# A change to a kernel

A Trainium2 kernel in Tile for eight cores. Each change is traced through the code before it is run; then its result is given, and at the end why.

## The inputs

From the reference program:

~~~python
kernel_name = 'mk_sandwich_d1_jaxref_r8_2f93e9'
_drawn_inputs = setup_float32
def setup_float32(seed: int=0):
    np.random.seed(seed)
    _w = jnp.asarray
    def _L0_attn_setup():
        import math
        import jax, jax.numpy as jnp
        import numpy as np
        N_HEAD = 16
        key = jax.random.key(0)
        k1, k2, k3, k4 = jax.random.split(key, 4)
        B, T, C, R = (4, 256, 128, 64)
        std = 0.02
        return {'hidden_states': jax.random.normal(k1, (B, T, C), dtype=jnp.float32), 'W_basis': jax.random.normal(k2, (R, C), dtype=jnp.float32) * std, 'W_v': jax.random.normal(k3, (C, C), dtype=jnp.float32) * std, 'b_v': jnp.zeros((C,), dtype=jnp.float32), 'W_o': jax.random.normal(k4, (C, C), dtype=jnp.float32) * std, 'b_o': jnp.zeros((C,), dtype=jnp.float32)}
    _L0_attn_in = _L0_attn_setup()
    def _L0_ffn_setup():
        import jax, jax.numpy as jnp
        import numpy as np
        D_IN, D_HID = (128, 512)
        def _ternary(key, shape):
            return jax.random.randint(key, shape, -1, 2).astype(jnp.float32)
        def _tlin(x, w, s):
            return jnp.einsum('bsi,oi->bso', x, w) * s
        key = jax.random.key(0)
        ks = jax.random.split(key, 12)
        inv = lambda fan: 1.0 / np.sqrt(fan).astype(np.float32)
        return {'x': jax.random.normal(ks[0], (4, 256, D_IN), dtype=jnp.float32), 'w1_w': _ternary(ks[1], (D_HID, D_IN)), 'w1_s': jax.random.uniform(ks[2], (D_HID,), dtype=jnp.float32) * inv(D_IN), 'w2_w': _ternary(ks[3], (D_HID, D_IN)), 'w2_s': jax.random.uniform(ks[4], (D_HID,), dtype=jnp.float32) * inv(D_IN), 'h1_w': _ternary(ks[5], (D_HID, D_HID)), 'h1_s': jax.random.uniform(ks[6], (D_HID,), dtype=jnp.float32) * inv(D_HID), 'h2_w': _ternary(ks[7], (D_HID, D_HID)), 'h2_s': jax.random.uniform(ks[8], (D_HID,), dtype=jnp.float32) * inv(D_HID), 'w3_w': _ternary(ks[9], (D_IN, D_HID)), 'w3_s': jax.random.uniform(ks[10], (D_IN,), dtype=jnp.float32) * inv(D_HID)}
    _L0_ffn_in = _L0_ffn_setup()
    _d = {'L0_attn_hidden_states': _L0_attn_in['hidden_states'], 'L0_attn_W_basis': _L0_attn_in['W_basis'], 'L0_attn_W_v': _L0_attn_in['W_v'], 'L0_attn_b_v': _L0_attn_in['b_v'], 'L0_attn_W_o': _L0_attn_in['W_o'], 'L0_attn_b_o': _L0_attn_in['b_o'], 'L0_ffn_w1_w': _L0_ffn_in['w1_w'], 'L0_ffn_w1_s': _L0_ffn_in['w1_s'], 'L0_ffn_w2_w': _L0_ffn_in['w2_w'], 'L0_ffn_w2_s': _L0_ffn_in['w2_s'], 'L0_ffn_h1_w': _L0_ffn_in['h1_w'], 'L0_ffn_h1_s': _L0_ffn_in['h1_s'], 'L0_ffn_h2_w': _L0_ffn_in['h2_w'], 'L0_ffn_h2_s': _L0_ffn_in['h2_s'], 'L0_ffn_w3_w': _L0_ffn_in['w3_w'], 'L0_ffn_w3_s': _L0_ffn_in['w3_s']}
    _x0 = _d['L0_attn_hidden_states']
    _d['L0_attn_hidden_states'] = jax.random.normal(jax.random.fold_in(jax.random.key(0), 1), (8, 1024, 128), dtype=_x0.dtype)
    del _x0
    return _d
def setup_float32(seed=0):
    import zlib
    import numpy as np
    out = dict(_drawn_inputs(seed))
    spreads = {'L0_attn_b_v': (0.0, 0.1), 'L0_attn_b_o': (0.0, 0.1)}
    factors = {}
    for name, (base, spread) in spreads.items():
        noise = np.random.default_rng([zlib.crc32(name.encode()), seed]).standard_normal(out[name].shape)
        drawn = base * np.exp(spread * noise) if base else spread * noise
        out[name] = jnp.asarray(drawn.astype(out[name].dtype))
    for name, factor in factors.items():
        out[name] = (out[name] * factor).astype(out[name].dtype)
    return out
def setup_inputs():
    return {k: jnp.asarray(v).astype(jnp.bfloat16) for k, v in setup_float32(0).items()}
~~~

## The kernel

This version passes the check below.

~~~python
import math
from contextlib import ExitStack
import concourse.bass as bass
import concourse.tile as tile
from concourse import mybir
from concourse.libnrt import PhysicalAddress, get_dma_mask_from_physical, logical_to_physical_core_id
BF = mybir.dt.bfloat16
F32 = mybir.dt.float32
I32 = mybir.dt.int32
ACT = mybir.ActivationFunctionType
ALU = mybir.AluOpType
AX = mybir.AxisListType
ENG = mybir.EngineType
EPS = 1e-5
NEG = -1e30
SAFE_SUM = 1e7
PIECES = [(0, 4), (4, 6), (6, 7), (7, 8)]
def input_shard_spec():
    rank = ("core_a", "core_b", "hbm")
    spec = {"L0_attn_hidden_states": (rank, None, None)}
    for nm in ("h1", "h2"):
        spec[f"L0_ffn_{nm}_w"] = (rank[1:], rank[0])
        spec[f"L0_ffn_{nm}_s"] = (rank[1:],)
    for nm in ("w1", "w2"):
        spec[f"L0_ffn_{nm}_w"] = (rank[1:], None)
        spec[f"L0_ffn_{nm}_s"] = (rank[1:],)
    return spec
def kernel(tc, ins, outs):
    nc = tc.nc
    x = ins["L0_attn_hidden_states"]
    out = outs[0]
    w = {k[3:]: v for k, v in ins.items()}
    with ExitStack() as es:
        const = es.enter_context(tc.tile_pool(name="const", bufs=1))
        work = es.enter_context(tc.tile_pool(name="work", bufs=4))
        small = es.enter_context(tc.tile_pool(name="small", bufs=8))
        psp = es.enter_context(tc.tile_pool(name="psp", bufs=8, space=bass.MemoryType.PSUM))
        dram = es.enter_context(tc.tile_pool(name="dram", bufs=1, space=bass.MemoryType.DRAM))
        es.enter_context(tc.manual_schedule(engines={ENG.PE, ENG.Activation, ENG.DVE, ENG.Pool, ENG.SP}))
        nc.scalar.preload_act_table_set("natural_log_exp_and_others")
        def bank(nm, shape, dt=F32):
            return psp.tile(shape, dt, name=nm, tag="ps")
        x_sb = const.tile([128, 8, 128], BF, name="x_sb")
        xv = x[0].rearrange("(t p) c -> p t c", p=128)
        wb = const.tile([64, 128], BF, name="wb")
        wo = const.tile([128, 128], BF, name="wo")
        wv = const.tile([128, 128], BF, name="wv")
        hn = const.tile([128, 2, 256], BF, name="hn")
        wn = const.tile([128, 2, 128], BF, name="wn")
        w3n = const.tile([128, 512], BF, name="w3n")
        scl = const.tile([128, 4], BF, name="scl")
        vec = {}
        def load_vec(nm):
            vb = const.tile([128, 1], BF, name="vb_" + nm)
            nc.sync.dma_start(out=vb[:], in_=w[nm][:].rearrange("(p t) -> p t", t=1))
            vec[nm] = vb
        nc.sync.dma_start(out=x_sb[:, 0:4, :], in_=xv[:, 0:4, :])
        nc.sync.dma_start(out=wv[:], in_=w["attn_W_v"][:, :])
        nc.sync.dma_start(out=wo[:], in_=w["attn_W_o"][:, :])
        nc.sync.dma_start(out=wb[:], in_=w["attn_W_basis"][:, :])
        nc.sync.dma_start(out=x_sb[:, 4:8, :], in_=xv[:, 4:8, :])
        load_vec("attn_b_v")
        load_vec("attn_b_o")
        for i, nm in enumerate(("ffn_h1", "ffn_h2", "ffn_w1", "ffn_w2")):
            nc.sync.dma_start(out=scl[:, i:i + 1], in_=w[nm + "_s"][:].rearrange("(p t) -> p t", t=1))
            nc.sync.dma_start(out=hn[:, i, :] if i < 2 else wn[:, i - 2, :], in_=w[nm + "_w"][:, :])
        load_vec("ffn_w3_s")
        nc.sync.dma_start(out=w3n[:], in_=w["ffn_w3_w"][:, :])
        mine = const.tile([128, 640], BF, name="mine")
        wall = const.tile([128, 8, 640], BF, name="wall")
        half = nc.scalar.partition_id() // 4
        recvs = [dram.tile([8, (b - a) * 128, 128], BF, name=f"recv{a}") for a, b in PIECES]
        cc = es.enter_context(tc.collective(replica_groups=[list(range(8))], shared_outs=[wall[:]] + [r[:] for r in recvs], sems=1 + len(PIECES)))
        warm = const.tile([128, 512], BF, name="warm")
        nc.vector.memset(warm[:], 0.0)
        ones = const.tile([128, 128], BF, name="ones")
        nc.vector.memset(ones[:], 1.0)
        neg = const.tile([128, 128], BF, name="neg")
        nc.vector.memset(neg[:], -1.0 / 128)
        epst = const.tile([128, 1], F32, name="epst")
        nc.vector.memset(epst[:], EPS)
        mhalf = const.tile([128, 2], F32, name="mhalf")
        nc.vector.memset(mhalf[:], -0.5)
        onef = const.tile([128, 1], F32, name="onef")
        nc.vector.memset(onef[:], 1.0)
        ident = const.tile([128, 128], BF, name="ident")
        nc.gpsimd.affine_select(out=ident[:], in_=ones[:], pattern=[[-1, 128]], compare_op=ALU.is_equal,
                                fill=0.0, base=0, channel_multiplier=1)
        cent = const.tile([128, 128], BF, name="cent")
        nc.gpsimd.affine_select(out=cent[:], in_=neg[:], pattern=[[-1, 128]], compare_op=ALU.not_equal,
                                fill=1.0 - 1.0 / 128, base=0, channel_multiplier=1)
        va = const.tile([128, 8, 130], BF, name="va")
        nc.gpsimd.memset(va[:, :, 128:129], 1.0)
        wps = bank("warmps", [128, 512])
        def keep_warm(n, cols=512):
            for _ in range(n):
                nc.tensor.matmul(wps[:, 0:cols], lhsT=warm[:, 0:128], rhs=warm[:, 0:cols], start=True, stop=True)
        keep_warm(5)
        xT = const.tile([128, 1024], BF, name="xT")
        LT = const.tile([64, 1024], BF, name="LT")
        mv0 = const.tile([128, 8, 2], F32, name="mv0")
        rs0 = const.tile([128, 8], F32, name="rs0")
        lvw = const.tile([128, 192], BF, name="lvw")
        tps = [None, None]
        def x_transpose(c):
            tps[c] = bank("tps", [128, 512], BF)
            for u in range(4):
                nc.tensor.transpose(tps[c][:, u * 128:(u + 1) * 128], x_sb[:, c * 4 + u, :], ident[:])
        def x_stats(t0, t1):
            sts = []
            for t in range(t0, t1):
                st = small.tile([128, 6], F32, name="st0")
                nc.vector.bn_stats(out=st[:], in_=x_sb[:, t, :])
                sts.append(st)
            for t in range(t0, t1):
                nc.vector.bn_aggr(out=mv0[:, t, :], in_=sts[t - t0][:])
        def x_rstd(c):
            d = rs0[:, c * 4:c * 4 + 4]
            nc.scalar.activation(out=d, in_=mv0[:, c * 4:c * 4 + 4, 1], func=ACT.Ln, bias=epst[:])
            nc.scalar.activation(out=d, in_=d, func=ACT.Exp, scale=-0.5)
        x_transpose(0)
        x_stats(0, 4)
        junk = const.tile([128, 128], BF, name="junk")
        nm = const.tile([128, 1], F32, name="negm")
        nc.scalar.activation(out=junk[:], in_=wv[:], func=ACT.Copy, scale=-1.0 / 128, accum_out=nm[:])
        wvc = const.tile([128, 128], BF, name="wvc")
        nc.scalar.activation(out=wvc[:], in_=wv[:], func=ACT.Identity, bias=nm[:])
        aps = bank("aps", [128, 512])
        nc.tensor.matmul(aps[:, 0:128], lhsT=wo[:], rhs=cent[:], start=True, stop=True)
        woT = const.tile([128, 128], BF, name="woT")
        nc.scalar.copy(woT[:], aps[:, 0:128])
        nc.scalar.copy(xT[:, 0:512], tps[0][:])
        wbps = bank("wbps", [128, 512])
        nc.tensor.matmul(wbps[:, 0:64], lhsT=wb[:], rhs=ident[0:64, 0:64], start=True, stop=True)
        wbT = const.tile([128, 64], BF, name="wbT")
        nc.vector.tensor_copy(wbT[:], wbps[:, 0:64])
        keep_warm(1, 256)
        nc.tensor.matmul(aps[:, 128:256], lhsT=wvc[:], rhs=woT[:], start=True, stop=True)
        nc.scalar.copy(lvw[:, 64:192], aps[:, 128:256])
        nc.tensor.matmul(wbps[:, 64:128], lhsT=cent[:], rhs=wbT[:], start=True, stop=True)
        nc.vector.tensor_copy(lvw[:, 0:64], wbps[:, 64:128])
        x_rstd(0)
        keep_warm(1, 256)
        x_transpose(1)
        nc.scalar.copy(xT[:, 512:1024], tps[1][:])
        x_stats(4, 8)
        x_rstd(1)
        lps = bank("lps", [128, 8, 64])
        vps = [None, None]
        lr = const.tile([128, 8, 64], BF, name="lr")
        def xcol(t):
            return xT[:, t * 128:(t + 1) * 128]
        def latent(c):
            for t in range(c * 4, c * 4 + 4):
                nc.tensor.matmul(lps[:, t, :], lhsT=xcol(t), rhs=lvw[:, 0:64], start=True, stop=True)
        def latent_rows(c):
            q = slice(c * 4, c * 4 + 4)
            nc.vector.tensor_tensor(out=lr[:, q, :], in0=lps[:, q, :], in1=rs0[:, q].unsqueeze(2).to_broadcast([128, 4, 64]), op=ALU.mult)
        def latent_cols(c):
            ltp = bank("ltp", [64, 512], BF)
            for u in range(4):
                nc.tensor.transpose(ltp[:, u * 128:(u + 1) * 128], lr[:, c * 4 + u, :], ident[:])
            nc.scalar.copy(LT[:, c * 512:(c + 1) * 512], ltp[:])
        def values_mm(c):
            vps[c] = bank("vps", [128, 4, 128])
            for u in range(4):
                nc.tensor.matmul(vps[c][:, u, :], lhsT=xcol(c * 4 + u), rhs=lvw[:, 64:192], start=True, stop=True)
        bias = const.tile([128, 128], F32, name="bias")
        def bias_row():
            nc.tensor.matmul(aps[:, 256:384], lhsT=vec["attn_b_v"][:].to_broadcast([128, 128]), rhs=woT[:], start=True, stop=False)
            nc.tensor.matmul(aps[:, 256:384], lhsT=vec["attn_b_o"][:].to_broadcast([128, 128]), rhs=cent[:], start=False, stop=True)
            nc.vector.tensor_copy(bias[:], aps[:, 256:384])
        def values(c):
            for u in range(4):
                t = c * 4 + u
                nc.vector.scalar_tensor_tensor(out=va[:, t, 0:128], in0=vps[c][:, u, :], scalar=rs0[:, t:t + 1], in1=bias[:],
                                               op0=ALU.mult, op1=ALU.add)
        dsc = const.tile([128, 4, 128], BF, name="dsc")
        dw3 = const.tile([128, 128], BF, name="dw3")
        w3T = const.tile([128, 4, 128], BF, name="w3T")
        act, dve = nc.scalar.copy, nc.vector.tensor_copy
        def scale_diag():
            nc.gpsimd.tensor_tensor(out=dsc[:], in0=ident[:].unsqueeze(1).to_broadcast([128, 4, 128]),
                                    in1=scl[:].unsqueeze(2).to_broadcast([128, 4, 128]), op=ALU.mult)
        def share_weights():
            ps = bank("wt", [128, 512])
            for i in range(2):
                for k in range(2):
                    nc.tensor.matmul(ps[:, (i * 2 + k) * 128:(i * 2 + k + 1) * 128], lhsT=hn[:, i, k * 128:(k + 1) * 128], rhs=dsc[:, i, :],
                                     start=True, stop=True)
            pw = bank("wtw", [128, 256])
            for i in range(2):
                nc.tensor.matmul(pw[:, i * 128:(i + 1) * 128], lhsT=wn[:, i, :], rhs=dsc[:, 2 + i, :], start=True, stop=True)
            nc.scalar.copy(mine[:, 0:512], ps[:])
            nc.scalar.copy(mine[:, 512:640], pw[:, bass.ds(half * 128, 128)])
            cc.remote_dma_broadcast_einops(wall[:], mine[:], remote_sem=cc.sems[0], repeat="R p f -> S p R f")
            cc.wait_inc(cc.sems[0], 16, acquire=[wall[:]])
        def hcols(layer, k, o):
            a = layer * 256 + (k % 2) * 128
            return wall[:, (k // 2) * 4 + o, a:a + 128]
        H1, H2 = 0, 1
        def prep_w3(e):
            ps = bank("w3p", [128, 4, 128])
            for i in range(4):
                nc.tensor.matmul(ps[:, i, :], lhsT=w3n[:, i * 128:(i + 1) * 128], rhs=dw3[:], start=True, stop=True)
            e(w3T[:], ps[:])
        pT = const.tile([128, 36 * 128], BF, name="pT")
        GROUPS = [[(0, 0, 1), (1, 0, 2)], [(2, 0, 3)], [(3, 0, 4)], [(4, 0, 4)], [(5, 0, 4)], [(4, 4, 5), (5, 4, 6)],
                  [(6, 0, 4)], [(7, 0, 4)], [(6, 4, 7)], [(7, 4, 8)]]
        pos = {}
        for grp in GROUPS:
            for j, i0, i1 in grp:
                for i in range(i0, i1):
                    pos[j, i] = len(pos) * 128
        def pblk(j, i, n=1):
            return pT[:, pos[j, i]:pos[j, i] + n * 128]
        xr = const.tile([128, 8, 128], BF, name="xr")
        xc = const.tile([128, 8, 128], BF, name="xc")
        xrc = const.tile([128, 8, 128], BF, name="xrc")
        xh = const.tile([128, 8, 128], BF, name="xh")
        xT2 = const.tile([128, 1024], BF, name="xT2")
        sall = const.tile([128, 8], F32, name="sall")
        hh = [const.tile([128, 4, 512], BF, name=f"hh{c}") for c in range(2)]
        ys = [None] * 4
        def lcol(t0, t1):
            return LT[:, t0 * 128:t1 * 128]
        def scores(gi):
            sk = bank("sk", [128, 512])
            n = 0
            for j, i0, i1 in GROUPS[gi]:
                for i in range(i0, i1):
                    nc.tensor.matmul(sk[:, n:n + 128], lhsT=lcol(i, i + 1), rhs=lcol(j, j + 1), start=True, stop=True)
                    n += 128
            j, i0, _ = GROUPS[gi][0]
            nc.scalar.activation(out=pblk(j, i0, n // 128), in_=sk[:, 0:n], func=ACT.Exp, scale=0.125)
        def masks(gi):
            for j, i0, i1 in GROUPS[gi]:
                if i1 == j + 1:
                    nc.gpsimd.affine_select(out=pblk(j, j), in_=pblk(j, j), pattern=[[1, 128]], compare_op=ALU.is_ge, fill=0.0, base=0,
                                            channel_multiplier=-1)
        def safe_scores(j, mq, mk):
            m2 = small.tile([128, 2], F32, name="m2")
            nb = (j + 4) // 4
            for b in range(nb):
                i0, i1 = b * 4, min(j + 1, b * 4 + 4)
                sq = bank("sq", [128, 512])
                n = (i1 - i0) * 128
                nc.tensor.matmul(sq[:, 0:n], lhsT=lcol(j, j + 1), rhs=lcol(i0, i1), start=True, stop=i1 <= j)
                if i1 == j + 1:
                    nc.tensor.matmul(sq[:, n - 128:n], lhsT=ident[:], rhs=mq[:], start=False, stop=True)
                nc.vector.tensor_reduce(out=m2[:, b:b + 1], in_=sq[:, 0:n], axis=AX.X, op=ALU.max, negate=True)
            if nb == 2:
                nc.vector.tensor_tensor(out=m2[:, 0:1], in0=m2[:, 0:1], in1=m2[:, 1:2], op=ALU.min)
            dm = work.tile([128, 128], BF, name="dm")
            nc.vector.tensor_scalar(out=dm[:], in0=ident[:], scalar1=m2[:, 0:1], scalar2=None, op0=ALU.mult)
            for b in range(nb):
                i0, i1 = b * 4, min(j + 1, b * 4 + 4)
                sk = bank("sks", [128, 512])
                n = (i1 - i0) * 128
                for i in range(i0, i1):
                    sl = sk[:, (i - i0) * 128:(i - i0 + 1) * 128]
                    nc.tensor.matmul(sl, lhsT=lcol(i, i + 1), rhs=lcol(j, j + 1), start=True, stop=False)
                    nc.tensor.matmul(sl, lhsT=ones[:], rhs=dm[:], start=False, stop=i != j)
                    if i == j:
                        nc.tensor.matmul(sl, lhsT=ident[:], rhs=mk[:], start=False, stop=True)
                nc.scalar.activation(out=pblk(j, i0, i1 - i0), in_=sk[:, 0:n], func=ACT.Exp, scale=0.125)
        def attend(pr):
            if ys[pr] is None:
                ys[pr] = bank("y", [128, 2, 129])
            for u in range(2):
                j = pr * 2 + u
                for i in range(j + 1):
                    nc.tensor.matmul(ys[pr][:, u, :], lhsT=pblk(j, i), rhs=va[:, i, 0:129], start=i == 0, stop=i == j)
        def sums(pr):
            nc.vector.tensor_copy(sall[:, pr * 2:pr * 2 + 2], ys[pr][:, :, 128])
        rsl = [None] * 4
        def pool_rstd(dst, var):
            nc.gpsimd.tensor_tensor(out=dst, in0=var, in1=mhalf[:, 0:var.shape[-1]], op=ALU.pow)
        def mean_square(dst, src):
            sq = work.tile([128, 128], BF, name="sq")
            nc.scalar.activation(out=sq[:], in_=src, func=ACT.Square, scale=1.0 / math.sqrt(128.0), accum_out=dst)
        def norm1(pr):
            mv = small.tile([128, 2, 2], F32, name="mv1")
            s = sall[:, pr * 2:pr * 2 + 2]
            s2 = small.tile([128, 2], F32, name="s2")
            sts = []
            for u in range(2):
                st = small.tile([128, 6], F32, name="st1")
                nc.vector.bn_stats(out=st[:], in_=ys[pr][:, u, 0:128])
                sts.append(st)
            nc.vector.scalar_tensor_tensor(out=s2[:], in0=s, scalar=EPS, in1=s, op0=ALU.mult, op1=ALU.mult)
            for u in range(2):
                nc.vector.bn_aggr(out=mv[:, u, :], in_=sts[u][:])
            nc.vector.tensor_tensor(out=s2[:], in0=s2[:], in1=mv[:, :, 1], op=ALU.add)
            rsl[pr] = small.tile([128, 2], F32, name="rs1")
            pool_rstd(rsl[pr][:], s2[:])
        def norm2(pr):
            ms = small.tile([128, 2], F32, name="ms")
            for u in range(2):
                t = pr * 2 + u
                nc.vector.scalar_tensor_tensor(out=xrc[:, t, :], in0=ys[pr][:, u, 0:128], scalar=rsl[pr][:, u:u + 1], in1=xc[:, t, :],
                                               op0=ALU.mult, op1=ALU.add)
                mean_square(ms[:, u:u + 1], xrc[:, t, :])
            ve = small.tile([128, 2], F32, name="ve")
            nc.gpsimd.tensor_scalar(out=ve[:], in0=ms[:], scalar1=EPS, scalar2=None, op0=ALU.add)
            rsl[pr] = small.tile([128, 2], F32, name="rs2")
            pool_rstd(rsl[pr][:], ve[:])
        def normed_rows(pr, eng):
            for u in range(2):
                t = pr * 2 + u
                if eng == "dve":
                    nc.vector.tensor_scalar(out=xh[:, t, :], in0=xrc[:, t, :], scalar1=rsl[pr][:, u:u + 1], scalar2=None, op0=ALU.mult)
                else:
                    nc.gpsimd.tensor_tensor(out=xh[:, t, :], in0=xrc[:, t, :], in1=rsl[pr][:, u:u + 1].to_broadcast([128, 128]), op=ALU.mult)
        def normed_cols(pr, eng):
            tp = bank("tp", [128, 256], BF)
            for u in range(2):
                nc.tensor.transpose(tp[:, u * 128:(u + 1) * 128], xh[:, pr * 2 + u, :], ident[:])
            eng(xT2[:, pr * 256:(pr + 1) * 256], tp[:])
        def mu_of(c):
            return mv0[:, c * 4:c * 4 + 4, 0].unsqueeze(2).to_broadcast([128, 4, 128])
        def residual_rows(c):
            q = slice(c * 4, c * 4 + 4)
            nc.gpsimd.tensor_tensor(out=xr[:, q, :], in0=xrc[:, q, :], in1=mu_of(c), op=ALU.add)
        def centred_rows(c):
            q = slice(c * 4, c * 4 + 4)
            nc.gpsimd.tensor_tensor(out=xc[:, q, :], in0=x_sb[:, q, :], in1=mu_of(c), op=ALU.subtract)
        def glu(c):
            cols = slice(c * 512, (c + 1) * 512)
            for o in range(4):
                p1 = bank("p1", [128, 512])
                nc.tensor.matmul(p1[:], lhsT=wall[:, o, 512:640], rhs=xT2[:, cols], start=True, stop=True)
                g = work.tile([128, 512], BF, name="g")
                nc.scalar.activation(out=g[:], in_=p1[:], func=ACT.Silu)
                p2 = bank("p2", [128, 512])
                nc.tensor.matmul(p2[:], lhsT=wall[:, 4 + o, 512:640], rhs=xT2[:, cols], start=True, stop=True)
                nc.vector.tensor_tensor(out=hh[c][:, o, :], in0=p2[:], in1=g[:], op=ALU.mult)
        latent(0)
        latent_rows(0)
        values_mm(0)
        bias_row()
        latent(1)
        centred_rows(0)
        latent_cols(0)
        latent_rows(1)
        values(0)
        latent_cols(1)
        values_mm(1)
        scale_diag()
        scores(0)
        masks(0)
        scores(1)
        masks(1)
        scores(2)
        masks(2)
        share_weights()
        values(1)
        attend(0)
        sums(0)
        norm1(0)
        scores(3)
        attend(1)
        sums(1)
        norm1(1)
        scores(4)
        scores(5)
        masks(5)
        scores(6)
        norm2(0)
        scores(7)
        scores(8)
        masks(8)
        norm2(1)
        scores(9)
        masks(9)
        attend(2)
        sums(2)
        attend(3)
        normed_rows(0, "dve")
        sums(3)
        normed_rows(1, "dve")
        centred_rows(1)
        residual_rows(0)
        nc.gpsimd.tensor_tensor(out=dw3[:], in0=cent[:], in1=vec["ffn_w3_s"][:].to_broadcast([128, 128]), op=ALU.mult)
        cps = bank("cps", [1, 8])
        nc.tensor.matmul(cps[:], lhsT=onef[:], rhs=sall[:], start=True, stop=True)
        ok = const.tile([1, 8], F32, name="ok")
        nc.vector.tensor_scalar(out=ok[:], in0=cps[:], scalar1=SAFE_SUM, scalar2=None, op0=ALU.is_le)
        okm = const.tile([1, 1], I32, name="okm")
        nc.vector.tensor_reduce(out=okm[:], in_=ok[:], axis=AX.X, op=ALU.min)
        nc.scalar.preload_act_table_set("silu_and_others")
        normed_cols(0, dve)
        normed_cols(1, dve)
        keep_warm(2)
        flag = nc.values_load(okm[0:1, 0:1], engines=[ENG.PE, ENG.Activation, ENG.DVE, ENG.Pool, ENG.SP], min_val=0, max_val=1)
        with tc.If(flag == 0):
            mq = const.tile([128, 128], BF, name="mq")
            nc.gpsimd.memset(mq[:], 0.0)
            mk = const.tile([128, 128], BF, name="mk")
            nc.gpsimd.affine_select(out=mk[:], in_=mq[:], pattern=[[1, 128]], compare_op=ALU.is_ge,
                                    fill=NEG, base=0, channel_multiplier=-1)
            nc.gpsimd.affine_select(out=mq[:], in_=mq[:], pattern=[[-1, 128]], compare_op=ALU.is_ge,
                                    fill=NEG, base=0, channel_multiplier=1)
            for pr in range(4):
                for u in range(2):
                    safe_scores(pr * 2 + u, mq, mk)
                attend(pr)
                sums(pr)
            for pr in range(2):
                norm1(pr)
                norm2(pr)
                normed_rows(pr, "dve")
                normed_cols(pr, dve)
            residual_rows(0)
            nc.scalar.preload_act_table_set("silu_and_others")
        o_sb = const.tile([128, 8, 128], BF, name="o_sb")
        a1 = [const.tile([128, 4, 512], BF, name=f"a1{c}") for c in range(2)]
        a2 = [const.tile([128, 4, 512], BF, name=f"a2{c}") for c in range(2)]
        def hidden_mm(src, wT, o, c0, n):
            p = bank("p", [128, 512])
            for k in range(4):
                nc.tensor.matmul(p[:, 0:n], lhsT=hcols(wT, k, o), rhs=src[:, k, c0:c0 + n], start=k == 0, stop=k == 3)
            return p
        def hidden_act(p, dst, o, c0, n):
            nc.scalar.activation(out=dst[:, o, c0:c0 + n], in_=p[:, 0:n], func=ACT.Gelu)
        def hidden(src, wT, dst, c0, n):
            for o in range(4):
                hidden_act(hidden_mm(src, wT, o, c0, n), dst, o, c0, n)
        xr2 = const.tile([128, 6, 128], BF, name="xr2")
        def regroup(t0, t1):
            rows = dram.tile([(t1 - t0) * 128, 128], BF, name=f"rows{t0}")
            nc.sync.dma_start(out=rows[:, :].rearrange("(t p) c -> p t c", p=128), in_=xr[:, t0:t1, :])
            nc.sync.dma_start(out=xr2[:, t0:t1, :], in_=rows[:, :].rearrange("(p u) c -> p u c", p=128))
        def project(t0, t1, piece):
            z = bank("z", [128, 2, 128])
            p0, p1 = piece
            n = p1 - p0
            c = p0 // 4
            a = (p0 % 4) * 128
            for i, t in enumerate(range(t0, t1)):
                for k in range(4):
                    nc.tensor.matmul(z[:, i, :], lhsT=a2[c][:, k, a:a + n * 128][:, t - p0::n], rhs=w3T[:, k, :], start=k == 0, stop=k == 3)
            return z, t0, t1, small.tile([128, 2], F32, name="rs3")
        def stats3(*zs):
            for z, t0, t1, rs in zs:
                n = t1 - t0
                mv = small.tile([128, 2, 2], F32, name="mv3")
                sts = []
                for i in range(n):
                    st = small.tile([128, 6], F32, name="st3")
                    nc.vector.bn_stats(out=st[:], in_=z[:, i, :])
                    sts.append(st)
                for i in range(n):
                    nc.vector.bn_aggr(out=mv[:, i, :], in_=sts[i][:])
                ve = small.tile([128, 2], F32, name="ve3")
                nc.vector.tensor_scalar(out=ve[:, 0:n], in0=mv[:, 0:n, 1], scalar1=EPS, scalar2=None, op0=ALU.add)
                pool_rstd(rs[:, 0:n], ve[:, 0:n])
        def rows3(zr):
            z, t0, t1, rs = zr
            for i, t in enumerate(range(t0, t1)):
                nc.vector.scalar_tensor_tensor(out=o_sb[:, t, :], in0=z[:, i, :], scalar=rs[:, i:i + 1], in1=(xr2 if t < 6 else xr)[:, t, :], op0=ALU.mult, op1=ALU.add)
        def masks_to_root():
            tot = 0
            root = logical_to_physical_core_id(0, 0)
            for r in range(1, 8):
                tot += bin(get_dma_mask_from_physical(logical_to_physical_core_id(r, 0), root)).count("1")
            return tot
        arrivals = masks_to_root()
        def send(pi):
            t0, t1 = PIECES[pi]
            recv = recvs[pi]
            ptc = lambda a: a.rearrange("(p u) c -> p u c", p=128)
            for arm in tc.SwitchCoreId([ENG.Pool, ENG.SP], n=128):
                rank = arm.logical % 8
                if rank:
                    phys = logical_to_physical_core_id(arm.logical - rank, 0)
                    pa = PhysicalAddress.from_phys(phys)
                    cc.remote_dma(ptc(recv[rank]), o_sb[:, t0:t1, :], remote_sem=cc.sems[1 + pi], pid=pa.pnc, routing_id=pa.rid,
                                  dma_engine_mask=get_dma_mask_from_physical(arm.pa.phys, phys))
                else:
                    nc.sync.dma_start(out=ptc(out[0][t0 * 128:t1 * 128, :]), in_=o_sb[:, t0:t1, :])
                    if pi == 0:
                        cc.wait_entry_barrier(synchronizes=[r[:] for r in recvs])
                    cc.wait_inc(cc.sems[1 + pi], arrivals, acquire=[recv[:]])
                    blocks = lambda a: a.rearrange("r (b q) c -> r b (q c)", q=16)
                    nc.sync.dma_start(out=blocks(out[1:8, t0 * 128:t1 * 128, :]), in_=blocks(recv[1:8, :, :]))
        regroup(0, 4)
        norm1(2)
        norm1(3)
        glu(0)
        norm2(2)
        norm2(3)
        normed_rows(2, "dve")
        normed_rows(3, "dve")
        prep_w3(act)
        hidden(hh[0], H1, a1[0], 0, 512)
        normed_cols(2, dve)
        normed_cols(3, dve)
        glu(1)
        residual_rows(1)
        regroup(4, 6)
        hidden(a1[0], H2, a2[0], 0, 512)
        ps_a = [hidden_mm(hh[1], H1, o, 0, 512) for o in range(2)]
        zs = project(0, 2, (0, 4)), project(2, 4, (0, 4))
        stats3(*zs)
        for o in range(2):
            hidden_act(ps_a[o], a1[1], o, 0, 512)
        rows3(zs[0])
        rows3(zs[1])
        for o in range(2, 4):
            hidden_act(hidden_mm(hh[1], H1, o, 0, 512), a1[1], o, 0, 512)
        send(0)
        hidden(a1[1], H2, a2[1], 0, 256)
        hidden(a1[1], H2, a2[1], 256, 128)
        z4 = project(4, 6, (4, 6))
        stats3(z4)
        hidden(a1[1], H2, a2[1], 384, 128)
        z6 = project(6, 7, (6, 7))
        stats3(z6)
        rows3(z4)
        z7 = project(7, 8, (7, 8))
        send(1)
        stats3(z7)
        rows3(z6)
        send(2)
        rows3(z7)
        send(3)
~~~

## The check

Each version is built for the chip and then run in the instruction-level simulator with its race detector on. The run must end, and the outputs must be finite and agree with the reference within bounds. A version can fail by a data race, a semaphore race, a deadlock, NaN or inf, wrong values, a read of memory that it has not written, or a refusal by the build. The simulator fills memory that was never written with NaN and refuses most reads of bytes that still belong to an earlier tile. Tile gives a tile its slot at its first write; tiles of one tag take their slots in the order in which the code first writes them, while other ready work may be reordered; a deadlock over slots is found when the kernel is built.

## Change 1, to the kernel above

~~~diff
--- before.py
+++ after.py
@@ -274,8 +274,8 @@
         def sums(pr):
             nc.vector.tensor_copy(sall[:, pr * 2:pr * 2 + 2], ys[pr][:, :, 128])
         rsl = [None] * 4
-        def pool_rstd(dst, var):
-            nc.gpsimd.tensor_tensor(out=dst, in0=var, in1=mhalf[:, 0:var.shape[-1]], op=ALU.pow)
+        def pool_rstd(dst, var, eps):
+            nc.gpsimd.scalar_tensor_tensor(out=dst, in0=var, scalar=eps, in1=mhalf[:, 0:var.shape[-1]], op0=ALU.add, op1=ALU.pow)
         def mean_square(dst, src):
             sq = work.tile([128, 128], BF, name="sq")
             nc.scalar.activation(out=sq[:], in_=src, func=ACT.Square, scale=1.0 / math.sqrt(128.0), accum_out=dst)
@@ -293,18 +293,25 @@
                 nc.vector.bn_aggr(out=mv[:, u, :], in_=sts[u][:])
             nc.vector.tensor_tensor(out=s2[:], in0=s2[:], in1=mv[:, :, 1], op=ALU.add)
             rsl[pr] = small.tile([128, 2], F32, name="rs1")
-            pool_rstd(rsl[pr][:], s2[:])
-        def norm2(pr):
-            ms = small.tile([128, 2], F32, name="ms")
+            pool_rstd(rsl[pr][:], s2[:], 0.0)
+        def norm2(pr, by_act):
+            var = small.tile([128, 2, 2], F32, name="mv2")
             for u in range(2):
                 t = pr * 2 + u
                 nc.vector.scalar_tensor_tensor(out=xrc[:, t, :], in0=ys[pr][:, u, 0:128], scalar=rsl[pr][:, u:u + 1], in1=xc[:, t, :],
                                                op0=ALU.mult, op1=ALU.add)
-                mean_square(ms[:, u:u + 1], xrc[:, t, :])
-            ve = small.tile([128, 2], F32, name="ve")
-            nc.gpsimd.tensor_scalar(out=ve[:], in0=ms[:], scalar1=EPS, scalar2=None, op0=ALU.add)
+                if by_act:
+                    mean_square(var[:, u, 1:2], xrc[:, t, :])
+            if not by_act:
+                sts = []
+                for u in range(2):
+                    st = small.tile([128, 6], F32, name="st2")
+                    nc.vector.bn_stats(out=st[:], in_=xrc[:, pr * 2 + u, :])
+                    sts.append(st)
+                for u in range(2):
+                    nc.vector.bn_aggr(out=var[:, u, :], in_=sts[u][:])
             rsl[pr] = small.tile([128, 2], F32, name="rs2")
-            pool_rstd(rsl[pr][:], ve[:])
+            pool_rstd(rsl[pr][:], var[:, :, 1], EPS)
         def normed_rows(pr, eng):
             for u in range(2):
                 t = pr * 2 + u
@@ -366,19 +373,18 @@
         scores(5)
         masks(5)
         scores(6)
-        norm2(0)
+        norm2(0, False)
         scores(7)
         scores(8)
         masks(8)
-        norm2(1)
         scores(9)
         masks(9)
+        norm2(1, False)
         attend(2)
         sums(2)
         attend(3)
         normed_rows(0, "dve")
         sums(3)
-        normed_rows(1, "dve")
         centred_rows(1)
         residual_rows(0)
         nc.gpsimd.tensor_tensor(out=dw3[:], in0=cent[:], in1=vec["ffn_w3_s"][:].to_broadcast([128, 128]), op=ALU.mult)
@@ -388,9 +394,10 @@
         nc.vector.tensor_scalar(out=ok[:], in0=cps[:], scalar1=SAFE_SUM, scalar2=None, op0=ALU.is_le)
         okm = const.tile([1, 1], I32, name="okm")
         nc.vector.tensor_reduce(out=okm[:], in_=ok[:], axis=AX.X, op=ALU.min)
+        normed_rows(1, "dve")
         nc.scalar.preload_act_table_set("silu_and_others")
-        normed_cols(0, dve)
-        normed_cols(1, dve)
+        normed_cols(0, act)
+        normed_cols(1, act)
         keep_warm(2)
         flag = nc.values_load(okm[0:1, 0:1], engines=[ENG.PE, ENG.Activation, ENG.DVE, ENG.Pool, ENG.SP], min_val=0, max_val=1)
         with tc.If(flag == 0):
@@ -408,7 +415,7 @@
                 sums(pr)
             for pr in range(2):
                 norm1(pr)
-                norm2(pr)
+                norm2(pr, False)
                 normed_rows(pr, "dve")
                 normed_cols(pr, dve)
             residual_rows(0)
@@ -452,9 +459,7 @@
                     sts.append(st)
                 for i in range(n):
                     nc.vector.bn_aggr(out=mv[:, i, :], in_=sts[i][:])
-                ve = small.tile([128, 2], F32, name="ve3")
-                nc.vector.tensor_scalar(out=ve[:, 0:n], in0=mv[:, 0:n, 1], scalar1=EPS, scalar2=None, op0=ALU.add)
-                pool_rstd(rs[:, 0:n], ve[:, 0:n])
+                pool_rstd(rs[:, 0:n], mv[:, 0:n, 1], EPS)
         def rows3(zr):
             z, t0, t1, rs = zr
             for i, t in enumerate(range(t0, t1)):
@@ -488,8 +493,8 @@
         norm1(2)
         norm1(3)
         glu(0)
-        norm2(2)
-        norm2(3)
+        norm2(2, True)
+        norm2(3, True)
         normed_rows(2, "dve")
         normed_rows(3, "dve")
         prep_w3(act)
~~~

### Trace

1. The hunks, in order.
 - `pool_rstd` gains `eps` and becomes one Pool `scalar_tensor_tensor` (add, then pow) with `mhalf` as `in1`.
 - `norm1` passes 0.0. `norm2` gains `by_act`. Tiles `ms` and `ve` go, and `mv2` [128,2,2] and `st2` [128,6] arrive in pool `small` (bufs=8).
 - In the main order `norm2(0, False)` stays in place. `norm2(1, False)` moves below `masks(9)`, and `normed_rows(1, "dve")` moves below the `okm` reduce.
 - `normed_cols(0/1)` evacuate PSUM with `act` instead of `dve`.
 - In the `If`, `norm2(pr, False)` is used.
 - `stats3` drops `ve3` and hands `mv[:, 0:n, 1]` straight to Pool.
 - After `glu(0)`, `norm2(2, True)` and `norm2(3, True)` are used.

2. Formula of the new Pool instruction. `in0=var, scalar=eps, in1=mhalf[...]`, `op0=ALU.add, op1=ALU.pow` gives (var + eps) to the power -0.5. In `norm1`, `s2` already holds EPS·s² + variance, so eps 0.0 adds nothing, as needed. In `norm2` and `stats3` the EPS formerly added in `ve` and `ve3` is now the scalar. No EPS is lost or doubled.

3. Operand legality. `var[:, :, 1]` is [128,2] with step 2 floats. `mhalf[:, 0:2]` is [128,2] and `dst` is [128,2], all F32. In `stats3` with n=1, `mv[:, 0:1, 1]` has last dimension 1, so `mhalf[:, 0:1]` and `rs[:, 0:1]` match. All are SBUF tiles: `s2`, `mv2` and `mv3` come from `small`, `mhalf` from `const`. The Trainium skill says Pool cannot touch PSUM, and no PSUM tile enters here. The partition dimension is dim 0, 128 rows, start 0 for both inputs, so the quadrant rule has nothing to catch.
 Does Pool take the `scalar_tensor_tensor` form at all? The unchanged code issues it only on `nc.vector`, while Pool already runs `tensor_tensor` with `pow` and `tensor_scalar` with add. The Trainium skill does not say that the combined form is barred on Pool or that it is allowed. This remains a residual risk of refusal.

4. Are all bytes of `mv2` that are read also written? With `by_act`, `mean_square(var[:, u, 1:2], ...)` writes column 1 for u=0 and u=1, and the ACT `accum_out` shape is [128,1] as before. Column 0 stays unwritten, and the only read is `var[:, :, 1]`. Without `by_act`, `bn_aggr(out=var[:, u, :])` writes mean and variance for both u. The unwritten NaN of column 0 is never touched.

5. Is variance the same quantity as mean square here? `xrc` is `ys`·rstd + `xc`. `ys` columns come from `va`, built from `woT` and `bias`. `woT` is centred by `cent`, and `bias` adds b_v·`woT` and b_o·`cent`, so the output rows have mean near zero. `xc` is `x_sb` minus the row mean. The mean of `xrc` is therefore only bf16 rounding, and the squared mean is negligible. The indices agree: `bn_stats` reads `xrc[:, pr * 2 + u, :]`, the same t just written. `x_stats` uses `bn_stats` on a bf16 [128,128] row in the same way, so both forms give the same value.

6. Slots in `small`.
 - `st2`: two per call with False. Calls are main 0 and 1, then `If` 0 and 1: eight tiles in all, for eight slots.
 - `mv2`: six calls. `rs2`: six, unchanged.
 - `mv3`: project(0,2), (2,4), z4, z6, z7 make five. Its reader is now Pool, but no slot is reused.
 - Every new tag fits without recycling. Space shrinks by three tags and grows by two small ones.

7. Moved `norm2(1)`: who reads its products? It reads `ys[1]` (written by `attend(1)`), `rsl[1]` from `norm1(1)` and `xc[:, 2:4]` from `centred_rows(0)`; all precede it. It writes `xrc[:, 2:4]` and a new `rsl[1]`. Readers are `normed_rows(1)`, now after `okm`, and `residual_rows(0)` on Pool, which reads `xrc[:, 0:4]`. Both still come later in the text. No `norm1(1)` or other assignment of `rsl[1]` falls between, so the name resolves to `rs2`.

8. Does moving it prolong a PSUM bank into a slot cycle? `ys[0]` and `ys[1]` are written and read again inside the `If` (`attend(pr)`, `norm1(pr)`), so they live until there in both versions. At the `attend(3)` point the long-lived banks are `wps` (used by `keep_warm(2)`), y0, y1, y2 and y3: five. Three remain for the last `sk`, then `cps` and two `tp`. The `sk` of `scores(9)` is released by its Exp, which precedes the `act` copies on ACT. `cps` is released by the DVE `ok` instruction. Even with `cps` and both `tp` open at once the total is eight. After both copies and `keep_warm(2)`, the last use of `wps`, four slots are free for the `If`'s `sq` and `sks`. No wait is on a later instruction.

9. Queue cycles in the new order.
 - DVE: `norm2(0)`, `norm2(1)`, `sums(2)`, `normed_rows(0)`, `sums(3)`, `ok`, `okm`, `normed_rows(1)`.
 - Pool: rstd of `norm1(1)`, `masks(5)`, rstd of `norm2(0)`, `masks(8)`, `masks(9)`, rstd of `norm2(1)`, `centred_rows(1)`, `residual_rows(0)`.
 - PE: scores, `attend(2)`, `attend(3)`, `cps`, transposes.
 - ACT: Exp 6 to 9, table preload, two copies.
 
 DVE `norm2(1)` needs only Pool's rstd of `norm1(1)`, well ahead. Pool's rstd of `norm2(1)` needs DVE `bn_aggr`, which needs nothing later. Pool `masks(8)` sits behind the rstd of `norm2(0)`, which needs DVE `norm2(0)`, which needs Pool's rstd of `norm1(0)`; all point backwards. `sums(2)` needs `attend(2)`, which needs masks 5 and Exp 6, earlier. `cps` on PE needs `sums(3)`; DVE reaches it through `normed_rows(0)`, which waits for Pool's rstd of `norm2(0)`. The transposes of `normed_cols(1)` need `normed_rows(1)`, and that needs Pool's rstd of `norm2(1)`, behind `masks(9)` and Exp 9 only. No cycle appears.

10. `normed_cols(..., act)`. `act` is `nc.scalar.copy`, bound before use. It reads a bf16 `tp` bank and writes `xT2`; ACT already copies a bf16 transpose bank in `x_transpose(1)`'s evacuation. The preceding preload selects `silu_and_others`; the Trainium skill states that cheap functions such as copy appear in every set. In the `If`, `normed_cols(pr, dve)` rewrites `xT2`: a write after write across ACT and DVE, followed by PE reads in `glu(0)`. These are tracked tile accesses, for which Tile emits the waits. Bank sharing between PE's transpose and the ACT read is the same tracked pair.

11. The `If` and the tail. In the `If`, ACT no longer does Square; the closing `preload_act_table_set("silu_and_others")` still restores the table before `glu`. After `glu(0)`, `norm2(2, True)` uses Square, as it did before the change. In `stats3`, Pool now waits for `bn_aggr` instead of the DVE add. Its place relative to `send(pi)` on Pool is unchanged: rstd of z4 and z6 before `send(1)`, z7's before `send(2)`. No collective semaphore count moves.

12. Weighing. The dataflow, slots and queue orders close. The riskiest new access is Pool's strided read of `mv2` column 1, closed by `bn_aggr(out=var[:, u, :])` or `mean_square(var[:, u, 1:2], ...)`. What stays open is only whether the build accepts `scalar_tensor_tensor` with `pow` on Pool, where no printed line argues against it. The forecast is a pass, with a build refusal as the next likeliest result.

Verdict before the run: it passes the check (chance of passing: 83 in 100).

### Result

The version was refused by the build.

~~~text
ValueError: I-348: Engine Pool is invalid for TensorScalarPtr instruction. Must be DVE. A scalar_tensor_tensor runs only on the Vector engine (DVE), and the compiler refuses the program. Use nc.vector.scalar_tensor_tensor
~~~

## Trying a fix

Step 3 named this risk: `pool_rstd` issues `scalar_tensor_tensor` on `nc.gpsimd`, and I-348 restricts that TensorScalarPtr form to DVE. The helper is its only Pool use. Pool needs two forms it already runs: `tensor_scalar` for the add, then `tensor_tensor` for `pow`, so every caller is mended.

~~~diff
--- before.py
+++ after.py
@@ -276,5 +276,6 @@
         rsl = [None] * 4
         def pool_rstd(dst, var, eps):
-            nc.gpsimd.scalar_tensor_tensor(out=dst, in0=var, scalar=eps, in1=mhalf[:, 0:var.shape[-1]], op0=ALU.add, op1=ALU.pow)
+            nc.gpsimd.tensor_scalar(out=dst, in0=var, scalar1=eps, scalar2=None, op0=ALU.add)
+            nc.gpsimd.tensor_tensor(out=dst, in0=dst, in1=mhalf[:, 0:var.shape[-1]], op=ALU.pow)
         def mean_square(dst, src):
             sq = work.tile([128, 128], BF, name="sq")
~~~

Both forms ran on Pool in the passing kernel, and the sum goes into `dst`, so no tile or slot is added. The `pow` then reads and rewrites `dst` on the same partitions, a tracked dependency; `masks` already works in place on Pool. EPS is still added once, and 0.0 in `norm1` changes nothing. What remains is a second fault that the refusal hid, in the moved `norm2(1)` or the `act` copies. A pass is likely. Chance of passing: 90 in 100.

The patched version passed the check.

The run confirms that `pool_rstd` builds with its two instructions split and that the second fault feared in the forecast does not show; the patched version was not run on a chip. The patch cures the fault. It gives up the fused add and power, and each of the six `norm1` calls gains a Pool add of 0.0, which a branch on `eps` in `pool_rstd` would avoid.

## Why change 1 failed

The deciding rule comes from the message: a `scalar_tensor_tensor` runs only on the Vector engine. Shapes, dtypes and values play no part.

The starting kernel had the form only on `nc.vector`, in `values`, `norm1`, `norm2` and `rows3`. Its Pool step was a plain `tensor_tensor` with `ALU.pow`.

The build refuses the failing version, so there is no program.

The trace in hindsight. Step 3 raised the right question, noted that the unchanged code issues the form only on `nc.vector`, and then left the point as "a residual risk of refusal". Step 12 went on to a pass because "no printed line argues against it", treating a missing rule as permission.

The printed code gave a strong hint. Each `scalar_tensor_tensor` stands on `nc.vector`, while Pool did the EPS addition in `norm2` as a separate `tensor_scalar` followed by `pow`, two Pool instructions where one would have served. Legality of add and pow in separate instructions does not establish legality of a fused opcode on that engine.

A smaller slip is in step 9: `attend(2)` does not need Exp 6. Its blocks, for j = 4 and 5, lie in groups 3, 4 and 5 of `GROUPS`, so it needs Exps 3 to 5 and `masks(5)`; group 6 holds j = 6, which `attend(3)` reads. The conclusion there does not change, since the Exps it does need are also earlier. The counts of step 6 are right, and the patched version adds no tile to them. It keeps the moved calls and the `act` copies, and its pass agrees with the conclusions of steps 8 and 9 that no cycle arises.

To carry over. When a change fuses two Pool instructions into one, check that the fused instruction itself exists on Pool: `scalar_tensor_tensor` is accepted on the Vector engine only, even where Pool takes its two operations separately.
